# A change to a kernel

A Trainium2 kernel in raw Bass. Each change is traced through the code before it is run; then its result is given, and at the end why.

## The inputs

From the reference program:

~~~python
kernel_name = 'mk_xattn_seq_d2_seqx_r8_9f3199'
~~~

The reference program's inputs, by name, type and shape:

~~~text
x: float32 [32, 128, 128]
ctx_1024: float32 [32, 77, 128]
L0_xattn_ln1_g: float32 [128]
L0_xattn_ln1_b: float32 [128]
L0_xattn_ln2_g: float32 [128]
L0_xattn_ln2_b: float32 [128]
L0_xattn_ln3_g: float32 [128]
L0_xattn_ln3_b: float32 [128]
L0_xattn_a1_wq: float32 [128, 128]
L0_xattn_a1_wk: float32 [128, 128]
L0_xattn_a1_wv: float32 [128, 128]
L0_xattn_a1_wo: float32 [128, 128]
L0_xattn_a1_bo: float32 [128]
L0_xattn_a2_wq: float32 [128, 128]
L0_xattn_a2_wk: float32 [128, 128]
L0_xattn_a2_wv: float32 [128, 128]
L0_xattn_a2_wo: float32 [128, 128]
L0_xattn_a2_bo: float32 [128]
L0_xattn_ff_w1: float32 [128, 1024]
L0_xattn_ff_b1: float32 [1024]
L0_xattn_ff_w2: float32 [512, 128]
L0_xattn_ff_b2: float32 [128]
L0_xattn_d_q1: float32 [1]
L0_xattn_d_k1: float32 [1]
L0_xattn_d_v1: float32 [1]
L0_xattn_d_w1: float32 [1]
L0_xattn_d_q2: float32 [1]
L0_xattn_d_k2: float32 [1]
L0_xattn_d_v2: float32 [1]
L0_xattn_d_w2: float32 [1]
L1_xattn_gq: float32 [128]
L1_xattn_bq: float32 [128]
L1_xattn_gkv: float32 [128]
L1_xattn_bkv: float32 [128]
L1_xattn_Wq: float32 [128, 128]
L1_xattn_Wkv: float32 [128, 256]
L1_xattn_Wproj: float32 [128, 128]
L1_xattn_bproj: float32 [128]
L1_xattn_gm: float32 [128]
L1_xattn_bm: float32 [128]
L1_xattn_W1: float32 [128, 512]
L1_xattn_b1: float32 [512]
L1_xattn_W2: float32 [512, 128]
L1_xattn_b2: float32 [128]
~~~

## The kernel

This version passes the check below. Parts that the changes do not touch are left out, as marked.

~~~python
from contextlib import ExitStack
import concourse.bass as bass
from concourse import mybir
ALU = mybir.AluOpType
ACT = mybir.ActivationFunctionType
AX = mybir.AxisListType
F32 = mybir.dt.float32
BF16 = mybir.dt.bfloat16
P = 128
B = 32
D = 128
M = 77
H = 16
DH = D // H
# ... lines 15 to 21 left out
HU = H // 2
BODY = 8
RING = 8
COLUMNS = ("L0_xattn_ln1_g", "L0_xattn_ln1_b", "L0_xattn_ln2_g", "L0_xattn_ln2_b", "L0_xattn_ln3_g",
           "L0_xattn_ln3_b", "L1_xattn_gq", "L1_xattn_bq", "L1_xattn_gkv", "L1_xattn_bkv",
           "L1_xattn_gm", "L1_xattn_bm")
ROWS = ("L0_xattn_a1_bo", "L0_xattn_a2_bo", "L0_xattn_ff_b2", "L1_xattn_bproj", "L1_xattn_b2")
DELTAS = tuple("L0_xattn_d_" + n for n in ("q1", "k1", "v1", "w1", "q2", "k2", "v2", "w2"))
class Step:
    def __init__(self, total, body, off, reg=None):
        self.total, self.body, self.off, self.reg = total, body, off, reg
    def has(self, lag):
        return self.reg is not None or 0 <= self.off - lag < self.total
    def at(self, lag, div=1, times=1, plus=0):
        k = (self.off - lag) // div * times + plus
        return k if self.reg is None else self.reg * (self.body // div * times) + k
    def mod(self, lag, m):
        return (self.off - lag) % m
# ... lines 40 to 48 left out
def wait(eng, sem, count):
    if not isinstance(count, int) or count > 0:
        eng.wait_ge(sem, count)
class Consts:
    pass
def load_and_constants(nc, ctx, a, sb, sem):
    c = Consts()
    c.x = sb("x_all", [P, B * D], F32)
    c.ident = sb("ident", [P, P], F32)
    c.identb = sb("identb", [P, P], BF16)
    c.col4 = sb("col4", [P, 4], F32)
    c.mask_k = sb("mask_k", [P, 4, P], BF16)
# ... lines 61 to 63 left out
    c.half = sb("minus_half", [P, 4], F32)
    c.eps = sb("eps", [P, 4], F32)
    c.round = sb("round_c", [P, 1], F32)
    c.qmax = sb("qmax_c", [P, 1], F32)
    c.mask_kf = sb("mask_kf", [P, 4, M], F32)
# ... lines 69 to 74 left out
    packed_rows = sb("rows", [3, len(ROWS) * D], F32)
# ... lines 76 to 78 left out
    cols = {n: packed_cols[:, k:k + 1] for k, n in enumerate(COLUMNS)}
    rows = {n: parts[:, k * D:(k + 1) * D] for k, n in enumerate(ROWS)}
# ... lines 81 to 88 left out
    c.wkv = sb("wkv_s", [D, 2 * D], F32)
    c.m1 = sb("m_w1_s", [D, HIDDEN], F32)
    c.m2 = sb("m_w2_s", [P, 4, D], F32)
    c.cols, c.rows, c.mats = cols, rows, mats
    s_load = sem("loaded_small")
    s_x = sem("loaded_x")
    s_w = sem("loaded_weights")
    s_set = sem("pool_set")
    s_dc = sem("dve_constants")
# ... lines 98 to 103 left out
    with nc.Block() as block:
# ... lines 105 to 116 left out
        def _(pool):
            for dst, src in big:
                pool.dma_start(dst, src).then_inc(s_w, 16)
            pool.memset(c.ident[:, :], 0.0).then_inc(s_set, 1)
            pool.memset(c.identb[:, :], 0.0).then_inc(s_set, 1)
# ... lines 122 to 125 left out
            pool.memset(c.half[:, :], -0.5)
            pool.memset(c.eps[:, :], EPS)
            pool.memset(c.round[:, :], ROUND)
            pool.memset(c.qmax[:, :], QMAX)
            pool.wait_ge(s_set, 4)
            for m in (c.ident, c.identb):
                pool.affine_select(out=m[:, :], in_=m[:, :], compare_op=ALU.not_equal, fill=1.0, base=0,
                                   pattern=[[-1, P]], channel_multiplier=1).then_inc(s_set, 1)
            for part in range(2):
                for k, n in enumerate((P, M)):
# ... lines 136 to 138 left out
                    pool.affine_select(out=t, in_=t, compare_op=ALU.not_equal, fill=1.0, base=-HU * part,
                                       pattern=[[-1, HU], [0, n]], channel_multiplier=1).then_inc(s_set, 1)
            pool.wait_ge(s_w, 16 * len(big))
        @block.vector
        def _(dve):
            dve.wait_ge(s_set, 6)
            dve.tensor_reduce(c.col4[:, :], c.ident[:, :].rearrange("p (q h d) -> p h q d", q=4, h=4),
                              AX.XY, ALU.add).then_inc(s_dc, 1)
            dve.wait_ge(s_dc, 1)
            dve.tensor_copy(c.mask_k[:, :, :], c.col4[:, :].unsqueeze(2).to_broadcast([P, 4, P]))
            dve.tensor_copy(c.mask_kf[:, :, :], c.col4[:, :].unsqueeze(2).to_broadcast([P, 4, M]))
# ... lines 150 to 152 left out
            for k in range(2):
                dve.tensor_copy(c.inv_dw[:, k, :], c.inv[:, 4 * k + 3:4 * k + 4].to_broadcast([P, HU]))
            n = 2
            src = packed_rows
            for k in range(3):
                dve.tensor_copy(part[:, :], src[:, :]).then_inc(s_dc, 1)
                dve.wait_ge(s_dc, n + 1)
                if k == 0:
                    dve.tensor_scalar(parts[:, :], part[:, :], c.ident[0:3, 0:1], None, ALU.mult).then_inc(s_dc, 1)
                else:
                    dve.scalar_tensor_tensor(parts[:, :], part[:, :], c.ident[0:3, k:k + 1], parts[:, :],
                                             ALU.mult, ALU.add).then_inc(s_dc, 1)
# ... lines 165 to 168 left out
            for k in range(2):
                dve.tensor_scalar(c.prod[:, 2 * k:2 * k + 1], c.d[:, 4 * k:4 * k + 1],
                                  c.d[:, 4 * k + 1:4 * k + 2], SCALE, ALU.mult, ALU.mult)
                dve.tensor_scalar(c.prod[:, 2 * k + 1:2 * k + 2], c.d[:, 4 * k + 2:4 * k + 3],
                                  c.d[:, 4 * k + 3:4 * k + 4], None, ALU.mult)
    return c
def load_context(sp, context, cst, s_ctx, s_read):
# ... lines 176 to 178 left out
    with sp.Fori(1, B // 4) as i:
        for p in range(2):
            sp.wait_ge(s_read, i * 2 + (p - 1))
            sp.dma_start(cst[:, p, :, :], pairs[bass.ds(i, 1), p].rearrange("a j s d -> (a j) s d"))\
              .then_inc(s_ctx[p], 16)
def quantised_attention(nc, c, context, layer, n_keys, g, b, wq, wk, wv, wo, bo):
    own = n_keys == P
    NK = n_keys
    tag = f"a{layer}_"
# ... lines 188 to 194 stand in the diff
        def sb(name, shape, dt):
            return ctx.enter_context(nc.sbuf_tensor(tag + name, shape, dt))
        def ps(name, shape, dt):
            return ctx.enter_context(nc.psum_tensor(tag + name, shape, dt))
        def sem(name):
            return ctx.enter_context(nc.semaphore(tag + name))
        st6 = sb("stats6", [P, 2, 6], F32)
        mv = sb("mean_var", [P, 2, 2, 2], F32)
        ve = sb("var_eps", [P, 2], F32)
        rstd = sb("rstd", [P, 2, 2], F32)
        hn = sb("normed", [P, 2, D], F32)
        hT = sb("normedT", [P, 2, P], F32)
        cT = sb("ctxT", [P, 2, NK], F32)
        yqk = sb("y_qk", [P, NQ], F32)
        yv = sb("y_v", [NK, 2, 2 * D], F32)
        lqk = sb("low_qk", [P, NQ], BF16)
        lv = sb("low_v", [NK, 2 * D], BF16)
        kint = sb("k_int", [P, 2, NK], BF16)
        qz = sb("q_by_quadrant", [P, 2, 4, 2 * P], BF16)
        kbd = sb("k_by_head", [P, 4, 4, NK], BF16)
        vint = sb("v_int", [NK, 2, 2, D], BF16)
        vbd = sb("v_by_head", [NK, 2, 2, 4, 4, 32], BF16)
        nm = sb("neg_max", [P, 2, HU], F32)
        mhl = sb("neg_max_parts", [P, 2, 2, HU], BF16)
        mTs = sb("neg_maxT", [P, 2, P], BF16)
        E = sb("exp", [P, RING, HU, NE], F32)
        half = sb("half_sums", [P, 2, HU, NE // 2], F32)
        sm = sb("sums", [P, 2, HU], F32)
        ri = sb("inv_sums", [P, 2, HU], F32)
        rr = sb("inv_sums_dw", [P, 2, HU], F32)
        pq = sb("p_int", [P, 2, HU, NK], BF16)
        pT = sb("z_intT", [NK, 2, HU * P], BF16)
        oTs = sb("outT", [P, P], F32)
        cst = sb("ctx_pair", [M, 2, 2, D], F32)
        S = ps("scores", [P, 2, 2, 512], F32)
        pT_ps = ps("pT", [P, HU * P], BF16)
        qk_ps = ps("t_qk", [P, 512], F32)
        y_ps = ps("v_out", [P, 512], F32)
        z_ps = ps("max_o", [P, 512], F32)
        oT_ps = z_ps[:, 0:P]
        mT_ps = z_ps[0:2 * HU, P:P + P // 2].bitcast(BF16)
        s_st6, s_stats, s_ve, s_rstd, s_hn = map(sem, ("stats6", "stats", "vareps", "rstd", "hn"))
        s_T, s_hT, s_proj, s_vp, s_yqk, s_yv = map(sem, ("T", "hT", "proj", "vp", "yqk", "yv"))
        s_low, s_int, s_kv, s_lowv, s_v = map(sem, ("low", "int", "k", "lowv", "v"))
        s_S, s_max, s_mh, s_mhl, s_mT, s_mTs, s_fold, s_exp = map(
            sem, ("scores", "max", "mh", "mhl", "mT", "mTs", "fold", "exp"))
        s_tree, s_sum, s_ri, s_rr, s_norm, s_pq = map(sem, ("tree", "sum", "ri", "rr", "norm", "pq"))
        s_pT, s_z, s_pv, s_oT, s_out, s_res = map(sem, ("pT", "z", "pv", "oT", "out", "res"))
        s_ctx = [sem(f"ctx{p}") for p in range(2)]
        s_zero = sem("zero")
        block = ctx.enter_context(nc.Block())
        @block.sync
# ... lines 247 to 263 stand in the diff
                        if k == 0:
                            wait(dve, s_stats, s.at(0, 4))
                        xk = c.x[:, bass.ds(s.at(0, 4, 2 * D, k * D), D)]
                        dve.bn_stats(st6[:, k, :], xk).then_inc(s_st6, 1)
                    dve.wait_ge(s_st6, s.at(0, 4, 2, 2))
                r8, r11 = s.mod(8, 2), s.mod(11, 2)
                if s.has(8):
# ... lines 271 to 274 left out
                if s.has(0) and s.mod(0, 4) == 0:
                    pp = s.mod(0, 8) // 4
                    dve.bn_aggr(mv[:, pp, 0, :], st6[:, 0, :])
                    dve.bn_aggr(mv[:, pp, 1, :], st6[:, 1, :]).then_inc(s_stats, 1)
                if s.has(11):
                    dve.wait_ge(s_tree, s.at(11, 1, 1, 1))
                    dve.tensor_reduce(sm[:, r11, :], half[:, r11, :, :], AX.X, ALU.add).then_inc(s_sum, 1)
                if s.has(8):
                    dve.wait_ge(s_max, s.at(8, 1, 1, 1))
                    wait(dve, s_mT, s.at(8, 1, 1, -1))
                    dve.tensor_scalar(mhl[:, r8, 0, :], nm[:, r8, :], ROUND512, ROUND512, ALU.add,
# ... lines 286 to 294 left out
                if s.has(6) and s.mod(6, 4) == 0:
                    dve.wait_ge(s_yqk, s.at(6, 4, 1, 1))
                    dve.tensor_scalar(lqk[:, :], yqk[:, :], ROUND, -128.0, ALU.subtract, ALU.max).then_inc(s_low, 1)
                if s.has(11) and s.mod(11, 4) == 0:
                    dve.wait_ge(s_yv, s.at(11, 4, 1, 1))
                    dve.tensor_scalar(lv[:, :], yv[:, s.mod(11, 8) // 4, :], ROUND, -128.0, ALU.subtract,
                                      ALU.max).then_inc(s_lowv, 1)
                if s.has(13):
                    dve.wait_ge(s_norm, s.at(13, 1, 1, 1))
                    wait(dve, s_pT, s.at(13, 1, 1, -1))
                    dve.tensor_scalar(pq[:, s.mod(13, 2), :, :], E[:, s.mod(13, RING), :, 0:NK],
                                      ROUND, ROUND, ALU.add, ALU.subtract).then_inc(s_pq, 1)
                if s.has(1) and s.mod(1, 4) == 0:
                    pp = s.mod(1, 8) // 4
                    dve.wait_ge(s_rstd, s.at(1, 4, 1, 1))
                    wait(dve, s_T, s.at(1, 4))
                    for k in range(2):
                        xk = c.x[:, bass.ds(s.at(1, 4, 2 * D, k * D), D)]
                        last = dve.tensor_scalar(hn[:, k, :], xk, mv[:, pp, k, 0:1], rstd[:, pp, k:k + 1],
                                                 ALU.subtract, ALU.mult)
# ... lines 315 to 322 stand in the diff
                    if s.reg is None and s.off == 6:
# ... lines 324 to 334 stand in the diff
                    wait(dve, s_pv, s.at(11, 4, 4, -4))
                    dve.tensor_scalar(vint[:, pv, :, :].rearrange("p s c -> p (s c)"), lv[:, :], 127.0, None, ALU.min)
                    if s.reg is None and s.off == 11:
                        dve.wait_ge(s_zero, 2)
                    for h in range(4):
                        cols = slice(DH * h, DH * h + DH)
                        last = dve.tensor_scalar(
                            vbd[:, pv, :, :, h, cols],
                            lv[:, :].rearrange("j (s q c) -> j s q c", s=2, q=4)[:, :, :, cols],
                            127.0, -1.0, ALU.min, ALU.mult)
                    last.then_inc(s_v, 1)
            run_steps(dve, step, UNITS, BODY, DEEP, DEEP + 2)
        @block.gpsimd
        def _(pool):
            pool.memset(qz[:, :, :, :].rearrange("p a q t -> p (a q t)"), 0.0).then_inc(s_zero, 1)
            pool.memset(vbd[:, :, :, :, :, :].rearrange("j a s q h c -> j (a s q h c)"), 0.0).then_inc(s_zero, 1)
# ... lines 351 to 354 left out
            def step(s):
                if s.has(10):
# ... lines 357 to 359 left out
                    pool.tensor_tensor(half[:, s.mod(10, 2), :, :], e[:, :, 0:NE // 2], e[:, :, NE // 2:NE],
                                       ALU.add).then_inc(s_tree, 1)
                if s.has(12):
                    pool.wait_ge(s_ri, s.at(12, 1, 1, 1))
                    pool.tensor_tensor(rr[:, s.mod(12, 2), :], ri[:, s.mod(12, 2), :], c.inv_dw[:, layer - 1, :],
                                       ALU.mult).then_inc(s_rr, 1)
                    pool.wait_ge(s_rr, s.at(12, 1, 1, 1))
# ... lines 367 to 375 stand in the diff
                    pool.tensor_tensor(ve[:, :], mv[:, pp, :, 1], c.eps[:, 0:2], ALU.add).then_inc(s_ve, 1)
                    pool.wait_ge(s_ve, s.at(0, 4, 1, 1))
                    wait(pool, s_hn, s.at(0, 4, 1, -1))
                    pool.tensor_tensor(rstd[:, pp, :], ve[:, :], c.half[:, 0:2], ALU.pow).then_inc(s_rstd, 1)
            run_steps(pool, step, UNITS, BODY, DEEP, DEEP + 2)
# ... lines 381 to 395 stand in the diff
                    act.activation(E[:, s.mod(9, RING), :, 0:NK],
                                   S[:, s.mod(9, 2), :, 0:4 * NK].rearrange("p b (h j) -> p b h j", h=4),
                                   ACT.Exp, scale=c_scores).then_inc(s_exp, 1)
                if s.has(3) and s.mod(3, 4) == 0:
                    act.wait_ge(s_T, s.at(3, 4, 1, 1))
                    wait(act, s_vp, s.at(3, 4))
                    act.activation(hT[:, :, :].rearrange("p s t -> p (s t)"), qk_ps[:, 0:2 * P], ACT.Identity,
                                   scale=g[:, 0:1], bias=b[:, 0:1]).then_inc(s_hT, 1)
                    if not own:
                        act.activation(cT[:, :, :].rearrange("p s t -> p (s t)"), qk_ps[:, 2 * P:NQ],
                                       ACT.Copy).then_inc(s_hT, 1)
                if s.has(5) and s.mod(5, 4) == 0:
                    act.wait_ge(s_proj, s.at(5, 4, 1, 1))
                    wait(act, s_low, s.at(5, 4))
                    act.activation(yqk[:, 0:2 * P], qk_ps[:, 0:2 * P], ACT.Identity, scale=inv[:, 0:1],
# ... lines 411 to 421 stand in the diff
                        act.wait_ge(s_zero, 3)
                    act.activation(mTs[0:2 * HU, s.mod(8, 2), :], mT_ps, ACT.Copy).then_inc(s_mTs, 1)
            run_steps(act, step, UNITS, BODY, DEEP, DEEP + 2)
        @block.tensor
        def _(pe):
            keys = hT if own else cT
            def step(s):
                if s.has(9):
                    pe.wait_ge(s_mTs, s.at(9, 1, 1, 1))
                    for k in range(2):
                        last = pe.matmul(S[:, s.mod(9, 2), k, 0:4 * NK], mTs[:, s.mod(9, 2), :],
# ... lines 433 to 458 stand in the diff
                    pp = s.mod(2, 8) // 4
                    if not own:
                        pe.wait_ge(s_ctx[pp], s.at(2, 8, 16, 16))
                    pe.wait_ge(s_hn, s.at(2, 4, 1, 1))
                    wait(pe, s_yqk, s.at(2, 4))
                    for k in range(2):
                        last = pe.transpose(qk_ps[:, k * P:(k + 1) * P], hn[:, k, :], c.ident[:, :])
                    if not own:
                        for k in range(2):
                            o = 2 * P + k * M
                            last = pe.transpose(qk_ps[:, o:o + M], cst[:, pp, k, :], c.ident[0:M, 0:M])
                    last.then_inc(s_T, 1)
                if s.has(4) and s.mod(4, 4) == 0:
                    n = 1 if own else 2
                    pe.wait_ge(s_hT, s.at(4, 4, n, n))
                    pe.matmul(qk_ps[:, 0:2 * P], wq[:, :], hT[:, :, :].rearrange("p s t -> p (s t)"),
                              start=True, stop=True)
# ... lines 476 to 494 stand in the diff
                    seq, hf = s.mod(7, 8) // 2, s.mod(7, 2)
                    for k in range(2):
                        last = pe.matmul(S[:, s.mod(7, 2), k, 0:4 * NK],
                                         qz[:, seq // 2, 2 * hf + k, (seq % 2) * P:(seq % 2) * P + P],
                                         kbd[:, seq, :, :].rearrange("p h j -> p (h j)"),
                                         start=True, stop=False, skip_group_check=True)
                    last.then_inc(s_S, 1)
                if s.has(8):
                    pe.wait_ge(s_mhl, s.at(8, 1, 1, 1))
                    pe.transpose(mT_ps, mhl[:, s.mod(8, 2), :, :].rearrange("p a h -> p (a h)"),
                                 c.identb[:, :]).then_inc(s_mT, 1)
# ... lines 506 to 512 stand in the diff
    bo = c.rows["L1_xattn_bproj"]
    gq, bq, gk, bk = (c.cols["L1_xattn_" + n] for n in ("gq", "bq", "gkv", "bkv"))
    with ExitStack() as ctx:
        def sb(name, shape, dt=F32):
            return ctx.enter_context(nc.sbuf_tensor("f_" + name, shape, dt))
        def ps(name, shape, dt=F32):
            return ctx.enter_context(nc.psum_tensor("f_" + name, shape, dt))
        def sem(name):
            return ctx.enter_context(nc.semaphore("f_" + name))
        cst = sb("ctx_pair", [M, 2, 2, D])
        st6 = sb("stats6", [P, 4, 6])
        mv = sb("mean_var", [P, 2, 4, 2])
        ve = sb("var_eps", [P, 4])
        rstd = sb("rstd", [P, 2, 4])
        hn = sb("normed", [P, 2, D])
        cn = sb("ctx_normed", [M, 2, D])
        hT = sb("normedT", [P, 2 * P])
        cT = sb("ctx_normedT", [P, 2, NK])
        qz = sb("q_by_quadrant", [P, 2, 4, 2 * P])
        kbd = sb("k_by_head", [P, 4, 4, NK])
        vbd = sb("v_by_head", [NK, 2, 2, 4, 4, 32])
        nm = sb("max", [P, HU])
        E = sb("exp", [P, RING, HU, NE])
        half = sb("half_sums", [P, 2, HU, NE // 2])
        sm = sb("sums", [P, 2, HU])
        ri = sb("inv_sums", [P, 2, HU])
        pT = sb("pT", [NK, 2, HU * P])
        oTs = sb("outT", [P, P])
        S = ps("scores", [P, 2, 512])
        pT_ps = ps("pT_ps", [P, HU * P])
        tq_ps = ps("t_qk", [P, 512])
        v_ps = ps("v", [P, 512])
# ... lines 545 to 550 stand in the diff
        s_S, s_max, s_sub, s_exp, s_tree, s_sum, s_ri, s_norm = map(
            sem, ("S", "max", "sub", "exp", "tree", "sum", "ri", "norm"))
        s_pT, s_pTs, s_pv, s_oTs, s_out, s_res = map(sem, ("pT", "pTs", "pv", "oTs", "out", "res"))
        block = ctx.enter_context(nc.Block())
        @block.sync
        def _(sp):
            load_context(sp, context, cst, s_ctx, s_hn)
        @block.gpsimd
        def _(pool):
            pool.memset(qz[:, :, :, :].rearrange("p a q t -> p (a q t)"), 0.0).then_inc(s_zero, 1)
            pool.memset(vbd[:, :, :, :, :, :].rearrange("j a s q h c -> j (a s q h c)"), 0.0).then_inc(s_zero, 1)
            pool.memset(E[:, :, :, NK:NE], 0.0).then_inc(s_zero, 1)
            pool.wait_ge(s_zero, 3)
            def step(s):
                if s.has(9):
                    pool.wait_ge(s_exp, s.at(9, 1, 1, 1))
                    wait(pool, s_sum, s.at(9, 1, 1, -1))
                    e = E[:, s.mod(9, RING), :, :]
                    pool.tensor_tensor(half[:, s.mod(9, 2), :, :], e[:, :, 0:NE // 2], e[:, :, NE // 2:NE],
                                       ALU.add).then_inc(s_tree, 1)
                if s.has(10):
                    pool.wait_ge(s_ri, s.at(10, 1, 1, 1))
                    e = E[:, s.mod(10, RING), :, 0:NK]
                    pool.tensor_tensor(e, e, ri[:, s.mod(10, 2), :].unsqueeze(2).to_broadcast([P, HU, NK]),
                                       ALU.mult).then_inc(s_norm, 1)
# ... lines 576 to 591 stand in the diff
                    pp = s.mod(0, 8) // 4
                    wait(dve, s_stats, s.at(0, 4))
                    dve.wait_ge(s_ctx[pp], s.at(0, 8, 16, 16))
                    for k in range(2):
                        dve.bn_stats(st6[:, k, :], c.x[:, bass.ds(s.at(0, 4, 2 * D, k * D), D)])
                    for k in range(2):
                        last = dve.bn_stats(st6[0:NK, 2 + k, :], cst[:, pp, k, :])
                    last.then_inc(s_st6, 1)
                    dve.wait_ge(s_st6, s.at(0, 4, 1, 1))
                if s.has(7):
# ... lines 602 to 607 stand in the diff
                    dve.tensor_tensor(
                        E[:, s.mod(7, RING), :, 0:NK].rearrange("p (b h) j -> p b h j", b=2), sc,
                        nm[:, :].rearrange("p (b h) -> p b h", b=2).unsqueeze(3).to_broadcast([P, 2, 4, NK]),
                        ALU.subtract).then_inc(s_sub, 1)
                if s.has(9):
                    dve.wait_ge(s_tree, s.at(9, 1, 1, 1))
                    dve.tensor_reduce(sm[:, s.mod(9, 2), :], half[:, s.mod(9, 2), :, :], AX.X,
                                      ALU.add).then_inc(s_sum, 1)
                if s.has(9):
# ... lines 617 to 631 stand in the diff
                    wait(dve, s_T, s.at(1, 4))
                    for k in range(2):
                        dve.tensor_scalar(hn[:, k, :], c.x[:, bass.ds(s.at(1, 4, 2 * D, k * D), D)],
                                          mv[:, pp, k, 0:1], rstd[:, pp, k:k + 1], ALU.subtract, ALU.mult)
                    for k in range(2):
# ... lines 637 to 660 stand in the diff
        @block.scalar
        def _(act):
            def step(s):
                if s.has(13) and s.mod(13, 2) == 1:
                    act.wait_ge(s_pv, s.at(13, 1, 1, 1))
                    wait(act, s_out, s.at(13, 2))
                    act.activation(oTs[:, :], o_ps[:, 0:P], ACT.Copy).then_inc(s_oTs, 1)
                if s.has(8):
                    act.wait_ge(s_sub, s.at(8, 1, 1, 1))
                    e = E[:, s.mod(8, RING), :, 0:NK]
                    act.activation(e, e, ACT.Exp, scale=SCALE).then_inc(s_exp, 1)
                if s.has(3) and s.mod(3, 4) == 0:
                    act.wait_ge(s_T, s.at(3, 4, 1, 1))
                    wait(act, s_vp, s.at(3, 4))
                    act.activation(hT[:, :], tq_ps[:, 0:2 * P], ACT.Identity, scale=gq[:, 0:1], bias=bq[:, 0:1])
                    act.activation(cT[:, :, :].rearrange("p s j -> p (s j)"), tq_ps[:, 2 * P:NQ], ACT.Identity,
                                   scale=gk[:, 0:1], bias=bk[:, 0:1]).then_inc(s_hT, 1)
                if s.has(5) and s.mod(5, 4) == 0:
                    act.wait_ge(s_qk, s.at(5, 4, 1, 1))
                    wait(act, s_S, s.at(5, 4, 4, -4))
                    if s.reg is None and s.off == 5:
                        act.wait_ge(s_zero, 1)
                    for q in range(4):
                        rows = slice(32 * q, 32 * q + 32)
                        last = act.activation(qz[rows, s.mod(5, 8) // 4, q, :], tq_ps[rows, 0:2 * P], ACT.Copy)
                    last.then_inc(s_q, 1)
                if s.has(11):
                    act.wait_ge(s_pT, s.at(11, 1, 1, 1))
                    wait(act, s_pv, s.at(11, 1, 1, -1))
                    act.activation(pT[:, s.mod(11, 2), :], pT_ps[0:NK, :], ACT.Copy).then_inc(s_pTs, 1)
            run_steps(act, step, UNITS, BODY, DEEP, DEEP + 2)
        @block.tensor
        def _(pe):
            def step(s):
                if s.has(12):
                    pe.wait_ge(s_pTs, s.at(12, 1, 1, 1))
                    pe.wait_ge(s_v, s.at(12, 4, 1, 1))
                    if s.mod(12, 2) == 0:
                        wait(pe, s_oTs, s.at(12, 2))
                    seq, hf = s.mod(12, 8) // 2, s.mod(12, 2)
                    for h in range(4):
                        for k in range(2):
                            q = 2 * hf + k
                            last = pe.matmul(o_ps[32 * q:32 * q + 32, 0:P],
                                             vbd[:, seq // 2, seq % 2, q, h, :],
                                             pT[:, s.mod(12, 2), (4 * k + h) * P:(4 * k + h + 1) * P],
                                             start=h == 0, stop=h == 3, skip_group_check=True)
                    last.then_inc(s_pv, 1)
                if s.has(11):
                    pe.wait_ge(s_norm, s.at(11, 1, 1, 1))
                    wait(pe, s_pTs, s.at(11))
                    for h in range(HU):
                        last = pe.transpose(pT_ps[0:NK, h * P:(h + 1) * P], E[:, s.mod(11, RING), h, 0:NK],
                                            c.ident[:, :])
                    last.then_inc(s_pT, 1)
                if s.has(13) and s.mod(13, 2) == 1:
                    pe.wait_ge(s_oTs, s.at(13, 2, 1, 1))
# ... lines 718 to 745 stand in the diff
                        last = pe.matmul(S[:, k, 0:4 * NK],
                                         qz[:, seq // 2, 2 * hf + k, (seq % 2) * P:(seq % 2) * P + P],
# ... lines 748 to 753 stand in the diff
    G = B // 4
    T = 4 * P
    DEEP = 2
    with ExitStack() as ctx:
        def sb(name, shape, dt=F32):
            return ctx.enter_context(nc.sbuf_tensor(tag + name, shape, dt))
        def ps(name, shape, dt=F32):
            return ctx.enter_context(nc.psum_tensor(tag + name, shape, dt))
        def sem(name):
            return ctx.enter_context(nc.semaphore(tag + name))
        st6 = sb("stats6", [P, 4, 6])
        mv = sb("mean_var", [P, 4, 2])
        ve = sb("var_eps", [P, 4])
        rstd = sb("rstd", [P, 4])
        hn = sb("normed", [P, 4, D])
        hT = sb("normedT", [P, T])
        gel = sb("gelu", [P, 2, T])
        U = sb("hidden", [P, 4, T])
# ... lines 772 to 774 left out
        out_ps = ps("out", [P, 4, D])
        s_st6, s_stats, s_ve, s_rstd, s_hn, s_T, s_hT = map(
            sem, ("stats6", "stats", "vareps", "rstd", "hn", "T", "hT"))
        s_h, s_gel, s_U, s_out, s_res, s_store = map(sem, ("h", "gel", "U", "out", "res", "store"))
        s_hid = s_U if gated else s_gel
        block = ctx.enter_context(nc.Block())
        if out is not None:
            @block.sync
            def _(sp):
                groups = out.rearrange("(i s) t d -> i t s d", s=4)
                with sp.Fori(0, G) as i:
                    sp.wait_ge(s_res, i + 1)
                    sp.dma_start(groups[bass.ds(i, 1)].rearrange("a t s d -> (a t) s d"),
                                 c.x[:, bass.ds(i * T, T)].rearrange("p (s d) -> p s d", s=4)).then_inc(s_store, 16)
                sp.wait_ge(s_store, 16 * G)
        @block.gpsimd
        def _(pool):
            def step(s):
                if s.has(0):
                    pool.wait_ge(s_stats, s.at(0, 1, 1, 1))
                    pool.tensor_tensor(ve[:, :], mv[:, :, 1], c.eps[:, :], ALU.add).then_inc(s_ve, 1)
                    pool.wait_ge(s_ve, s.at(0, 1, 1, 1))
                    pool.tensor_tensor(rstd[:, :], ve[:, :], c.half[:, :], ALU.pow).then_inc(s_rstd, 1)
            run_steps(pool, step, G, 1, DEEP, DEEP)
        @block.vector
        def _(dve):
            def step(s):
                if s.has(0):
                    wait(dve, s_stats, s.at(0))
                    for k in range(4):
                        last = dve.bn_stats(st6[:, k, :], c.x[:, bass.ds(s.at(0, 1, T, k * D), D)])
                    last.then_inc(s_st6, 1)
                    dve.wait_ge(s_st6, s.at(0, 1, 1, 1))
                if s.has(2):
                    dve.wait_ge(s_out, s.at(2, 1, 1, 1))
                    xg = c.x[:, bass.ds(s.at(2, 1, T), T)]
                    dve.tensor_tensor(xg, out_ps[:, :, :].rearrange("p s d -> p (s d)"), xg,
                                      ALU.add).then_inc(s_res, 1)
                if s.has(0):
                    for k in range(4):
                        last = dve.bn_aggr(mv[:, k, :], st6[:, k, :])
                    last.then_inc(s_stats, 1)
                    dve.wait_ge(s_rstd, s.at(0, 1, 1, 1))
                    wait(dve, s_T, s.at(0))
# ... lines 819 to 821 left out
                    last.then_inc(s_hn, 1)
                if gated and s.has(1):
                    for m in range(4):
                        dve.wait_ge(s_gel, s.at(1, 1, 4, m + 1))
                        if m == 0:
                            wait(dve, s_out, s.at(1))
                        dve.scalar_tensor_tensor(U[:, m, :], a_ps[:, m % 2, :], b1[:, m:m + 1], gel[:, m % 2, :],
                                                 ALU.add, ALU.mult).then_inc(s_U, 1)
            run_steps(dve, step, G, 1, DEEP, DEEP)
        @block.scalar
        def _(act):
            def step(s):
                if s.has(1):
                    for m in range(4):
                        act.wait_ge(s_h, s.at(1, 1, 4, m + 1))
                        if gated:
                            wait(act, s_U, s.at(1, 1, 4, m - 1))
                            act.activation(gel[:, m % 2, :], g_ps[:, m % 2, :], ACT.Gelu,
                                           bias=b1[:, 4 + m:5 + m]).then_inc(s_gel, 1)
                        else:
                            if m == 0:
                                wait(act, s_out, s.at(1))
                            act.activation(U[:, m, :], a_ps[:, m % 2, :], ACT.Gelu,
                                           bias=b1[:, m:m + 1]).then_inc(s_gel, 1)
                if s.has(0):
                    act.wait_ge(s_T, s.at(0, 1, 1, 1))
                    act.activation(hT[:, :], T_ps[:, :], ACT.Identity, scale=g[:, 0:1],
                                   bias=b[:, 0:1]).then_inc(s_hT, 1)
            run_steps(act, step, G, 1, DEEP, DEEP)
        @block.tensor
        def _(pe):
            def step(s):
# ... lines 854 to 863 left out
                if s.has(0):
                    pe.wait_ge(s_hn, s.at(0, 1, 1, 1))
# ... lines 866 to 868 left out
                    last.then_inc(s_T, 1)
                if s.has(1):
                    wait(pe, s_res, s.at(1))
# ... lines 872 to 877 left out
                    last.then_inc(s_out, 1)
            run_steps(pe, step, G, 1, DEEP, DEEP)
def build(nc, a, out):
    with ExitStack() as ctx:
        def sb(name, shape, dt):
            return ctx.enter_context(nc.sbuf_tensor(name, shape, dt))
        def sem(name):
            return ctx.enter_context(nc.semaphore(name))
        c = load_and_constants(nc, ctx, a, sb, sem)
# ... lines 887 to 915 left out
~~~

## The check

Each version is built for the chip and then run in the instruction-level simulator with its race detector on. The run must end, and the outputs must be finite and agree with the reference within bounds. A version can fail by a data race, a semaphore race, a deadlock, NaN or inf, wrong values, a read of memory that it has not written, or a refusal by the build. The simulator fills memory that was never written with NaN and refuses most reads of bytes that still belong to an earlier tile.

## Change 1, to the kernel above

~~~diff
--- before.py
+++ after.py
@@ -188,7 +188,7 @@
     inv = c.inv[:, 4 * (layer - 1):4 * layer]
     c_scores = c.prod[:, 2 * (layer - 1):2 * (layer - 1) + 1]
     c_out = c.prod[:, 2 * (layer - 1) + 1:2 * layer]
-    DEEP = 17
+    DEEP = 18
     NE = NK + NK % 2
     NQ = 2 * P + 2 * NK
     with ExitStack() as ctx:
@@ -247,17 +247,12 @@
         def _(sp):
             if not own:
                 load_context(sp, context, cst, s_ctx, s_T)
-        def k_by_head(eng, pp):
-            for k in range(2):
-                last = eng.tensor_tensor(kbd[:, 2 * pp + k, :, :], kint[:, k, :].unsqueeze(1).to_broadcast([P, 4, NK]),
-                                         c.mask_k[:, :, 0:NK], ALU.mult)
-            last.then_inc(s_kv, 1)
         @block.vector
         def _(dve):
             def step(s):
-                if s.has(17) and s.mod(17, 2) == 1:
-                    dve.wait_ge(s_out, s.at(17, 2, 1, 1))
-                    xb = c.x[:, bass.ds(s.at(17, 2, D, 0), D)]
+                if s.has(18) and s.mod(18, 2) == 1:
+                    dve.wait_ge(s_out, s.at(18, 2, 1, 1))
+                    xb = c.x[:, bass.ds(s.at(18, 2, D, 0), D)]
                     dve.tensor_tensor(xb, y_ps[:, 0:D], xb, ALU.add).then_inc(s_res, 1)
                 if s.has(0) and s.mod(0, 4) == 0:
                     for k in range(2):
@@ -315,8 +310,6 @@
                     last.then_inc(s_hn, 1)
                 if s.has(6) and s.mod(6, 4) == 0:
                     pp = s.mod(6, 8) // 4
-                    if not own:
-                        wait(dve, s_kv, s.at(6, 4))
                     dve.wait_ge(s_low, s.at(6, 4, 1, 1))
                     dve.tensor_scalar(kint[:, :, :].rearrange("p s j -> p (s j)"), lqk[:, 2 * P:NQ], 127.0, None,
                                       ALU.min).then_inc(s_int, 1)
@@ -324,11 +317,13 @@
                         dve.wait_ge(s_zero, 1)
                     for q in range(4):
                         rows = slice(32 * q, 32 * q + 32)
-                        last = dve.tensor_scalar(qz[rows, pp, q, :], lqk[rows, 0:2 * P], 127.0, None, ALU.min)
-                    last.then_inc(s_int, 1)
-                    if own:
-                        dve.wait_ge(s_int, s.at(6, 4, 2, 2))
-                        k_by_head(dve, pp)
+                        dve.tensor_scalar(qz[rows, pp, q, :], lqk[rows, 0:2 * P], 127.0, None, ALU.min)
+                    dve.wait_ge(s_int, s.at(6, 4, 1, 1))
+                    for k in range(2):
+                        last = dve.tensor_tensor(kbd[:, 2 * pp + k, :, :],
+                                                 kint[:, k, :].unsqueeze(1).to_broadcast([P, 4, NK]),
+                                                 c.mask_k[:, :, 0:NK], ALU.mult)
+                    last.then_inc(s_kv, 1)
                 if s.has(11) and s.mod(11, 4) == 0:
                     pv = s.mod(11, 8) // 4
                     dve.wait_ge(s_lowv, s.at(11, 4, 1, 1))
@@ -367,9 +362,6 @@
                     e = E[:, s.mod(12, RING), :, 0:NK]
                     pool.tensor_tensor(e, e, rr[:, s.mod(12, 2), :].unsqueeze(2).to_broadcast([P, HU, NK]),
                                        ALU.mult).then_inc(s_norm, 1)
-                if not own and s.has(6) and s.mod(6, 4) == 0:
-                    pool.wait_ge(s_int, s.at(6, 4, 2, 2))
-                    k_by_head(pool, s.mod(6, 8) // 4)
                 if s.has(0) and s.mod(0, 4) == 0:
                     pp = s.mod(0, 8) // 4
                     pool.wait_ge(s_stats, s.at(0, 4, 1, 1))
@@ -381,15 +373,20 @@
         @block.scalar
         def _(act):
             def step(s):
+                if s.has(17) and s.mod(17, 2) == 1:
+                    act.wait_ge(s_pv, s.at(17, 1, 1, 1))
+                    wait(act, s_out, s.at(17, 2))
+                    act.activation(oTs[:, :], oT_ps, ACT.Copy, scale=c_out).then_inc(s_oT, 1)
+                if s.has(15):
+                    act.wait_ge(s_pT, s.at(15, 1, 1, 1))
+                    wait(act, s_pv, s.at(15, 1, 1, -1))
+                    act.activation(pT[:, s.mod(15, 2), :], pT_ps[0:NK, :], ACT.Relu, scale=-1.0,
+                                   bias=c.qmax[0:NK, 0:1]).then_inc(s_z, 1)
                 if s.has(5) and s.mod(5, 4) == 0:
                     act.wait_ge(s_vp, s.at(5, 4, 1, 1))
                     wait(act, s_lowv, s.at(5, 4, 1, -1))
                     act.activation(yv[:, s.mod(5, 8) // 4, :], y_ps[0:NK, 0:2 * D], ACT.Identity,
                                    scale=inv[0:NK, 2:3], bias=c.round[0:NK, 0:1]).then_inc(s_yv, 1)
-                if s.has(16) and s.mod(16, 2) == 1:
-                    act.wait_ge(s_pv, s.at(16, 1, 1, 1))
-                    wait(act, s_out, s.at(16, 2))
-                    act.activation(oTs[:, :], oT_ps, ACT.Copy, scale=c_out).then_inc(s_oT, 1)
                 if s.has(9):
                     act.wait_ge(s_fold, s.at(9, 1, 1, 1))
                     wait(act, s_pq, s.at(9, 1, 1, -RING + 1))
@@ -411,11 +408,6 @@
                                    bias=c.round[:, 0:1])
                     act.activation(yqk[:, 2 * P:NQ], qk_ps[:, 2 * P:NQ], ACT.Identity, scale=inv[:, 1:2],
                                    bias=c.round[:, 0:1]).then_inc(s_yqk, 1)
-                if s.has(14):
-                    act.wait_ge(s_pT, s.at(14, 1, 1, 1))
-                    wait(act, s_pv, s.at(14, 1, 1, -1))
-                    act.activation(pT[:, s.mod(14, 2), :], pT_ps[0:NK, :], ACT.Relu, scale=-1.0,
-                                   bias=c.qmax[0:NK, 0:1]).then_inc(s_z, 1)
                 if s.has(8):
                     act.wait_ge(s_mT, s.at(8, 1, 1, 1))
                     if s.reg is None and s.off == 8:
@@ -433,26 +425,19 @@
                                          c.pick[NK][:, k, :, :].rearrange("r h j -> r (h j)"),
                                          start=False, stop=True, skip_group_check=True)
                     last.then_inc(s_fold, 1)
-                if s.has(14):
-                    pe.wait_ge(s_pq, s.at(14, 1, 1, 1))
-                    wait(pe, s_z, s.at(14))
-                    for h in range(HU):
-                        last = pe.transpose(pT_ps[0:NK, h * P:(h + 1) * P], pq[:, s.mod(14, 2), h, :],
-                                            c.identb[:, :])
-                    last.then_inc(s_pT, 1)
-                if s.has(15):
-                    pe.wait_ge(s_z, s.at(15, 1, 1, 1))
-                    pe.wait_ge(s_v, s.at(15, 4, 1, 1))
-                    if s.mod(15, 2) == 0:
-                        wait(pe, s_oT, s.at(15, 2))
-                    seq, hf = s.mod(15, 8) // 2, s.mod(15, 2)
+                if s.has(16):
+                    pe.wait_ge(s_z, s.at(16, 1, 1, 1))
+                    pe.wait_ge(s_v, s.at(16, 4, 1, 1))
+                    if s.mod(16, 2) == 0:
+                        wait(pe, s_oT, s.at(16, 2))
+                    seq, hf = s.mod(16, 8) // 2, s.mod(16, 2)
                     pe.matmul(oT_ps[64 * hf:64 * hf + 64, :], vint[:, seq // 2, seq % 2, 64 * hf:64 * hf + 64],
                               c.full[0:NK, :], start=True, stop=False, skip_group_check=True)
                     for h in range(4):
                         for k in range(2):
                             q = 2 * hf + k
                             last = pe.matmul(oT_ps[32 * q:32 * q + 32, :], vbd[:, seq // 2, seq % 2, q, h, :],
-                                             pT[:, s.mod(15, 2), (4 * k + h) * P:(4 * k + h + 1) * P],
+                                             pT[:, s.mod(16, 2), (4 * k + h) * P:(4 * k + h + 1) * P],
                                              start=False, stop=h == 3, skip_group_check=True)
                     last.then_inc(s_pv, 1)
                 if s.has(2) and s.mod(2, 4) == 0:
@@ -476,19 +461,26 @@
                     pe.matmul(qk_ps[:, 2 * P:NQ], wk[:, :], keys[:, :, :].rearrange("p s t -> p (s t)"),
                               start=True, stop=True).then_inc(s_proj, 1)
                     wait(pe, s_yv, s.at(4, 4))
-                    if s.has(17):
-                        pe.wait_ge(s_res, s.at(16, 2))
+                    if s.has(18):
+                        pe.wait_ge(s_res, s.at(18, 2, 1, 1))
                     for k in range(2):
                         last = pe.matmul(y_ps[0:NK, k * D:(k + 1) * D], keys[:, k, :], wv[:, :],
                                          start=True, stop=True)
                     last.then_inc(s_vp, 1)
-                if s.has(16) and s.mod(16, 2) == 1:
-                    pe.wait_ge(s_oT, s.at(16, 2, 1, 1))
-                    wait(pe, s_res, s.at(16, 2))
+                if s.has(17) and s.mod(17, 2) == 1:
+                    pe.wait_ge(s_oT, s.at(17, 2, 1, 1))
+                    wait(pe, s_res, s.at(17, 2))
                     v_read = s.at(5, 4, 1, 1)
                     pe.wait_ge(s_yv, min(B // 2, v_read) if s.reg is None else v_read)
                     pe.matmul(y_ps[:, 0:D], oTs[:, :], wo[:, :], start=True, stop=False)
                     pe.matmul(y_ps[:, 0:D], c.ones[:, :], bo[:, :], start=False, stop=True).then_inc(s_out, 1)
+                if s.has(14):
+                    pe.wait_ge(s_pq, s.at(14, 1, 1, 1))
+                    wait(pe, s_z, s.at(14))
+                    for h in range(HU):
+                        last = pe.transpose(pT_ps[0:NK, h * P:(h + 1) * P], pq[:, s.mod(14, 2), h, :],
+                                            c.identb[:, :])
+                    last.then_inc(s_pT, 1)
                 if s.has(7):
                     pe.wait_ge(s_kv, s.at(7, 4, 1, 1))
                     wait(pe, s_exp, s.at(7, 1, 1, -1))
@@ -506,7 +498,7 @@
             run_steps(pe, step, UNITS, BODY, DEEP, DEEP + 2)
 def float_attention(nc, c, context):
     NK = M
-    DEEP = 14
+    DEEP = 15
     NE = NK + NK % 2
     NQ = 2 * P + 2 * NK
     wq, wo = c.mats["L1_xattn_Wq"], c.mats["L1_xattn_Wproj"]
@@ -545,6 +537,7 @@
         o_ps = ps("oT", [P, 512])
         out_ps = ps("project", [P, 512])
         s_ctx = [sem(f"ctx{p}") for p in range(2)]
+        s_one = sem("one")
         s_zero, s_st6, s_stats, s_ve, s_rstd, s_hn, s_T, s_hT = map(
             sem, ("zero", "stats6", "stats", "vareps", "rstd", "hn", "T", "hT"))
         s_qk, s_q, s_k, s_vp, s_v = map(sem, ("qk", "q", "k", "vp", "v"))
@@ -576,16 +569,15 @@
                 if s.has(0) and s.mod(0, 4) == 0:
                     pp = s.mod(0, 8) // 4
                     pool.wait_ge(s_stats, s.at(0, 4, 1, 1))
-                    pool.tensor_tensor(ve[:, 0:2], mv[:, pp, 0:2, 1], c.eps[:, 0:2], ALU.add)
-                    pool.tensor_tensor(ve[0:NK, 2:4], mv[0:NK, pp, 2:4, 1], c.eps[0:NK, 0:2], ALU.add).then_inc(s_ve, 1)
+                    pool.tensor_tensor(ve[:, :], mv[:, pp, :, 1], c.eps[:, :], ALU.add).then_inc(s_ve, 1)
                     pool.wait_ge(s_ve, s.at(0, 4, 1, 1))
                     wait(pool, s_hn, s.at(0, 4, 1, -1))
-                    pool.tensor_tensor(rstd[:, pp, 0:2], ve[:, 0:2], c.half[:, 0:2], ALU.pow)
-                    pool.tensor_tensor(rstd[0:NK, pp, 2:4], ve[0:NK, 2:4], c.half[0:NK, 0:2],
-                                       ALU.pow).then_inc(s_rstd, 1)
+                    pool.tensor_tensor(rstd[:, pp, :], ve[:, :], c.half[:, :], ALU.pow).then_inc(s_rstd, 1)
             run_steps(pool, step, UNITS, BODY, DEEP, DEEP + 2)
         @block.vector
         def _(dve):
+            dve.memset(mv[:, :, :, :].rearrange("p a k v -> p (a k v)"), 1.0).then_inc(s_one, 1)
+            dve.wait_ge(s_one, 1)
             def step(s):
                 sc = S[:, :, 0:4 * NK].rearrange("p b (h j) -> p b h j", h=4)
                 if s.has(0) and s.mod(0, 4) == 0:
@@ -602,6 +594,15 @@
                     dve.wait_ge(s_S, s.at(7, 1, 1, 1))
                     dve.tensor_reduce(nm[:, :].rearrange("p (b h) -> p b h", b=2), sc, AX.X,
                                       ALU.max).then_inc(s_max, 1)
+                if s.has(15) and s.mod(15, 2) == 1:
+                    dve.wait_ge(s_out, s.at(15, 2, 1, 1))
+                    xb = c.x[:, bass.ds(s.at(15, 2, D, 0), D)]
+                    dve.tensor_tensor(xb, out_ps[:, 0:D], xb, ALU.add).then_inc(s_res, 1)
+                if s.has(0) and s.mod(0, 4) == 0:
+                    for k in range(4):
+                        rows = slice(0, P if k < 2 else NK)
+                        last = dve.bn_aggr(mv[rows, pp, k, :], st6[rows, k, :])
+                    last.then_inc(s_stats, 1)
                 if s.has(7):
                     dve.wait_ge(s_max, s.at(7, 1, 1, 1))
                     wait(dve, s_pT, s.at(7, 1, 1, -RING + 1))
@@ -617,15 +618,6 @@
                     dve.wait_ge(s_sum, s.at(9, 1, 1, 1))
                     wait(dve, s_norm, s.at(9, 1, 1, -1))
                     dve.reciprocal(ri[:, s.mod(9, 2), :], sm[:, s.mod(9, 2), :]).then_inc(s_ri, 1)
-                if s.has(14) and s.mod(14, 2) == 1:
-                    dve.wait_ge(s_out, s.at(14, 2, 1, 1))
-                    xb = c.x[:, bass.ds(s.at(14, 2, D, 0), D)]
-                    dve.tensor_tensor(xb, out_ps[:, 0:D], xb, ALU.add).then_inc(s_res, 1)
-                if s.has(0) and s.mod(0, 4) == 0:
-                    for k in range(4):
-                        rows = slice(0, P if k < 2 else NK)
-                        last = dve.bn_aggr(mv[rows, pp, k, :], st6[rows, k, :])
-                    last.then_inc(s_stats, 1)
                 if s.has(1) and s.mod(1, 4) == 0:
                     pp = s.mod(1, 8) // 4
                     dve.wait_ge(s_rstd, s.at(1, 4, 1, 1))
@@ -637,24 +629,22 @@
                         last = dve.tensor_scalar(cn[:, k, :], cst[:, pp, k, :], mv[0:NK, pp, 2 + k, 0:1],
                                                  rstd[0:NK, pp, 2 + k:3 + k], ALU.subtract, ALU.mult)
                     last.then_inc(s_hn, 1)
-                if s.has(5) and s.mod(5, 4) == 0:
-                    pp = s.mod(5, 8) // 4
-                    dve.wait_ge(s_q, s.at(5, 4, 1, 1))
-                    for k in range(2):
+                for k in range(2):
+                    if s.has(5 + k) and s.mod(5 + k, 4) == 0:
+                        dve.wait_ge(s_q, s.at(5 + k, 4, 1, 1))
                         o = 2 * P + k * NK
-                        last = dve.tensor_tensor(kbd[:, 2 * pp + k, :, :],
-                                                 tq_ps[:, o:o + NK].unsqueeze(1).to_broadcast([P, 4, NK]),
-                                                 c.mask_kf[:, :, :], ALU.mult)
-                    last.then_inc(s_k, 1)
-                if s.has(9) and s.mod(9, 4) == 0:
-                    dve.wait_ge(s_vp, s.at(9, 4, 1, 1))
-                    wait(dve, s_pv, s.at(9, 4, 4, -4))
-                    if s.reg is None and s.off == 9:
+                        dve.tensor_tensor(kbd[:, s.mod(5 + k, 8) // 2 + k, :, :],
+                                          tq_ps[:, o:o + NK].unsqueeze(1).to_broadcast([P, 4, NK]),
+                                          c.mask_kf[:, :, :], ALU.mult).then_inc(s_k, 1)
+                if s.has(10) and s.mod(10, 4) == 0:
+                    dve.wait_ge(s_vp, s.at(10, 4, 1, 1))
+                    wait(dve, s_pv, s.at(10, 4, 4, -4))
+                    if s.reg is None and s.off == 10:
                         dve.wait_ge(s_zero, 2)
                     for h in range(4):
                         cols = slice(DH * h, DH * h + DH)
                         last = dve.tensor_copy(
-                            vbd[:, s.mod(9, 8) // 4, :, :, h, cols],
+                            vbd[:, s.mod(10, 8) // 4, :, :, h, cols],
                             v_ps[0:NK, 0:2 * D].rearrange("j (s q c) -> j s q c", s=2, q=4)[:, :, :, cols])
                     last.then_inc(s_v, 1)
             run_steps(dve, step, UNITS, BODY, DEEP, DEEP + 2)
@@ -718,28 +708,13 @@
                     wait(pe, s_res, s.at(13, 2))
                     pe.matmul(out_ps[:, 0:D], oTs[:, :], wo[:, :], start=True, stop=False)
                     pe.matmul(out_ps[:, 0:D], c.ones[:, :], bo[:, :], start=False, stop=True).then_inc(s_out, 1)
-                if s.has(2) and s.mod(2, 4) == 0:
-                    pe.wait_ge(s_hn, s.at(2, 4, 1, 1))
-                    wait(pe, s_k, s.at(2, 4))
-                    for k in range(2):
-                        pe.transpose(tq_ps[:, k * P:(k + 1) * P], hn[:, k, :], c.ident[:, :])
-                    for k in range(2):
-                        o = 2 * P + k * NK
-                        last = pe.transpose(tq_ps[:, o:o + NK], cn[:, k, :], c.ident[0:NK, 0:NK])
-                    last.then_inc(s_T, 1)
                 if s.has(4) and s.mod(4, 4) == 0:
                     pe.wait_ge(s_hT, s.at(4, 4, 1, 1))
                     pe.matmul(tq_ps[:, 0:2 * P], wq[:, :], hT[:, :], start=True, stop=True)
                     pe.matmul(tq_ps[:, 2 * P:NQ], c.wkv[:, 0:D], cT[:, :, :].rearrange("p s j -> p (s j)"),
                               start=True, stop=True).then_inc(s_qk, 1)
-                if s.has(6) and s.mod(6, 4) == 0:
-                    wait(pe, s_v, s.at(6, 4))
-                    for k in range(2):
-                        last = pe.matmul(v_ps[0:NK, k * D:(k + 1) * D], cT[:, k, :], c.wkv[:, D:2 * D],
-                                         start=True, stop=True)
-                    last.then_inc(s_vp, 1)
                 if s.has(6):
-                    pe.wait_ge(s_k, s.at(6, 4, 1, 1))
+                    pe.wait_ge(s_k, s.at(6, 2, 1, 1))
                     wait(pe, s_sub, s.at(6))
                     seq, hf = s.mod(6, 8) // 2, s.mod(6, 2)
                     for k in range(2):
@@ -748,6 +723,21 @@
                                          kbd[:, seq, :, :].rearrange("p h j -> p (h j)"),
                                          start=True, stop=True)
                     last.then_inc(s_S, 1)
+                if s.has(2) and s.mod(2, 4) == 0:
+                    pe.wait_ge(s_hn, s.at(2, 4, 1, 1))
+                    wait(pe, s_k, s.at(2, 4, 2))
+                    for k in range(2):
+                        pe.transpose(tq_ps[:, k * P:(k + 1) * P], hn[:, k, :], c.ident[:, :])
+                    for k in range(2):
+                        o = 2 * P + k * NK
+                        last = pe.transpose(tq_ps[:, o:o + NK], cn[:, k, :], c.ident[0:NK, 0:NK])
+                    last.then_inc(s_T, 1)
+                if s.has(6) and s.mod(6, 4) == 0:
+                    wait(pe, s_v, s.at(6, 4))
+                    for k in range(2):
+                        last = pe.matmul(v_ps[0:NK, k * D:(k + 1) * D], cT[:, k, :], c.wkv[:, D:2 * D],
+                                         start=True, stop=True)
+                    last.then_inc(s_vp, 1)
             run_steps(pe, step, UNITS, BODY, DEEP, DEEP + 2)
 def feed_forward(nc, c, gated, g, b, w1, b1, w2, b2, out=None):
     tag = "g_" if gated else "m_"
~~~

### Trace

1. Hunks in the diff's order.
 - quantised_attention `DEEP` 17 to 18.
 - `k_by_head` helper removed; the residual add on the vector engine moves from lag 17 to 18 (`s_out`, `c.x`, `y_ps`, `s_res`).
 - Lag 6, vector: wait on `s_kv` removed; `qz` writes lose their increment; `kbd` is always written by the vector engine; `s_int` counts 1 per group instead of 2.
 - Pool: `kbd` block removed.
 - Scalar: `oTs` copy lag 16 to 17 and `pT` copy lag 14 to 15, both moved to the front of the step.
 - Tensor: PV matmuls lag 15 to 16, out projection lag 16 to 17, transposes of `pq` stay at lag 14 but move later; the guard on the V projection becomes `s.has(18)` with `s_res` at `s.at(18, 2, 1, 1)`.
 - float_attention `DEEP` 14 to 15, new `s_one` and memset of `mv`, whole-width `ve`/`rstd`, `bn_aggr` moved, residual lag 14 to 15, `kbd` split over lags 5 and 6 with `s_k` 2 per group, `vbd` copy lag 9 to 10, tensor blocks reordered.

2. `DEEP`. The largest lag is 18 in one function and 15 in the other, equal to the new `DEEP`. The body of `run_steps` is left out, but the same relation (17 with 17, 14 with 14) held before.

3. `kbd` and `qz`, lag 6. Group g: the `kint` write raises `s_int` to g+1, and `dve.wait_ge(s_int, s.at(6, 4, 1, 1))` asks g+1. At off=6 that is 1, at off=10 it is 2. Pool no longer reads `s_int`. Does the tensor engine still wait for `qz`? It waits for `s_kv` at `s.at(7, 4, 1, 1)`; the increment sits on the last `kbd` multiply, which follows the `qz` writes on the same engine, whose queue the Trainium skill describes as strict FIFO. One wait on `s_int` also stands between. `kint` and `lqk` are now read only by the vector engine, so the removed `s_kv` wait guarded a reader that is gone. Closed.

4. Scalar and tensor lags in quantised attention. `pT`: the tensor engine transposes unit u at step u+14, scalar copies at u+15, PV runs at u+16. The transpose at step t waits `s_z` ≥ t-14, satisfied by scalar step t, whose lag-15 block needs `s_pT` only from tensor step t-1. The copy's `wait(act, s_pv, s.at(15, 1, 1, -1))` needs unit u-2, done at tensor step t-1. No cycle.
 `z_ps` holds both `oT_ps` and `mT_ps` in one bank. Can the scalar read of `oT_ps` at step t meet the tensor write of `mT_ps` at step t-1? Scalar step t-1 ends with `act.wait_ge(s_mT, ...)` for that same write, so the read comes later. The write of step t comes after the lag-17 wait on `s_oT`, when t is even. Closed.
 `vbd`/`vint`: the vector engine at off=19 (g=2) waits `s_pv` ≥ 4; unit 3 runs at tensor step 19, in the second block of that step, whose inputs come from scalar step 18. Closed.

5. `y_ps`, first trips. The out projection runs where off-17 is odd: off=18 gives `s_out`=1, off=20 gives `s_out`=2, off=22 gives 3. The vector engine adds where off-18 is odd: off=19 waits `s_out` ≥ (1)//2+1 = 1 and makes `s_res`=1; off=21 waits `s_out` ≥ 2 and makes `s_res`=2.
 The V projection runs where off-4 is a multiple of 4: 4, 8, 12, 16, 20. `s.has(18)` first holds at off=20.

6. Is the wait at off=20 met? `pe.wait_ge(s_res, s.at(18, 2, 1, 1))` asks (20-18)//2 + 1 = 2. `s_res`=2 needs the vector step 21, which needs `s_out`=2. That increment belongs to the out projection of tensor step 20, off-17 = 3. In the tensor step the lag-4 block stands before `if s.has(17) and s.mod(17, 2) == 1:`. So the tensor engine waits in step 20 for an instruction that it issues later in step 20.
 Check against the old version: at off=20 it asked `s.at(16, 2)` = 2, and projections then ran at off=17 and 19, so two had been issued. The old constant does not disagree with this counting; only off=18 has run in the new one.
 No other instruction shown raises `s_res` in this function. The wait cannot be met.
 The count does not depend on the loop form: with a register, `s.at` adds the same amount to both the needed and the produced counts, and later steps 24, 28 have the same offset of one.

7. Is step 20 reached? Step 18 projection: `v_read` = (18-5)//4+1 = 4, and the V groups issued at 4, 8, 12, 16 are read by scalar steps 5, 9, 13, 17, so `s_yv`=4. `wait(pe, s_res, s.at(17, 2))` is 0. `s_oT` ≥ 1 comes from scalar step 18, which waits `s_pv` ≥ 2, unit 1, at tensor step 17. Reached. At step 20 the earlier blocks also pass: lag 9 and lag 16 need scalar steps 19 and 20, lag 2 does not run since 18 is not a multiple of 4.

8. A second suspicion on `y_ps`. At off=20 the projection asks `s_yv` ≥ (15)//4+1 = 4, while the V projection of group 4 issued just before it would be read by scalar step 21 as `s_yv`=5. The shift to even steps broke this wait: the projection would overwrite unread V values. It is a real overlap in the code, but it stands after the wait that never ends, so it is not executed.

9. float_attention, briefly. `mv` is filled with 1.0 on all partitions before `bn_aggr`, so the whole-width `ve` reads written bytes; `s_one` orders the memset. The `pp` used by the moved `bn_aggr` is still the one set in the lag-0 block, after the wait on `s_st6`.
 `kbd` index at lag 5+k: `s.mod(5 + k, 8) // 2 + k` gives 0,1 then 2,3. `s_k` is 2g+1 and 2g+2; the scores of unit u ask u//2+1, and the transposes of group g ask 2g, met at vector step 4g+2, which needs tensor step 4g+1 at most. The scalar wait on `s_S` ahead of `s_q` covers reuse of `kbd`. Closed.

10. Weighing. The tensor engine's wait in step 20 of the first quantised attention is certain on every schedule: it needs `s_res`=2 while only one projection was issued. The `y_ps` overlap of step 8 lies behind it. Nothing found before off=20 is a race. The forecast is a hang, with the tensor engine waiting on `s_res` and the vector engine on `s_out`.

Verdict before the run: it deadlocks (chance of passing: 3 in 100).

### Result

The version deadlocked.

~~~text
DeadlockException: Deadlock detected!
simulate(): machine quiescent with 14 timeline(s) still parked — deadlock:
  Core 0: PE waits for DVE, DVE waits for PE.
  The program has branches, so an instruction said to be still to come may never run.
  Core 0: PE is stuck at I-2063 (Matmult, kernel.py:467): a1_res (Sem140) is 1 and must be >= 2. DVE I-491 (TensorTensor, kernel.py:256) would add 1, but comes 1 instruction after I-8927, where DVE is stuck; 14 more instructions would add to it.
  Core 0: DVE is stuck at I-8927 (FusedRegOps, just before kernel.py:256): a1_out (Sem139) is 1 and must be >= 2. PE I-2071 (Matmult, kernel.py:476) would add 1, but comes 5 instructions after I-2063, where PE is stuck; 14 more instructions would add to it.
  Core 0: ACT is stuck at I-1459 (Activation, kernel.py:415): a1_mT (Sem125) is 12 and must be >= 13. PE I-2093 (Matmult, kernel.py:496) would add 1, but comes 20 instructions after I-2063, where PE is stuck; 19 more instructions would add to it.
  Core 0: SP is stuck at I-2975 (EventSemaphore, just before kernel.py:178): barrier_Pool_Activation_PE_DVE_SP_release (Sem97) is 0 and must be >= 1. PL I-2978 (EventSemaphore, just before kernel.py:344) would add 4, but comes 101 instructions after I-1151, where PL is stuck; 4 more instr
~~~

## Trying a fix

Step 6 found it: PE at I-2063 wants a1_res 2 while DVE at I-8927 wants a1_out 2, five PE instructions later. Moving the lag-17 projection ahead of the lag-4 block supplies that increment. It also cures step 8's overlap, where `v_read` omitted the group just issued.

~~~diff
--- before.py
+++ after.py
@@ -454,4 +454,11 @@
                             last = pe.transpose(qk_ps[:, o:o + M], cst[:, pp, k, :], c.ident[0:M, 0:M])
                     last.then_inc(s_T, 1)
+                if s.has(17) and s.mod(17, 2) == 1:
+                    pe.wait_ge(s_oT, s.at(17, 2, 1, 1))
+                    wait(pe, s_res, s.at(17, 2))
+                    v_read = s.at(5, 4, 1, 1)
+                    pe.wait_ge(s_yv, min(B // 2, v_read) if s.reg is None else v_read)
+                    pe.matmul(y_ps[:, 0:D], oTs[:, :], wo[:, :], start=True, stop=False)
+                    pe.matmul(y_ps[:, 0:D], c.ones[:, :], bo[:, :], start=False, stop=True).then_inc(s_out, 1)
                 if s.has(4) and s.mod(4, 4) == 0:
                     n = 1 if own else 2
@@ -468,11 +475,4 @@
                                          start=True, stop=True)
                     last.then_inc(s_vp, 1)
-                if s.has(17) and s.mod(17, 2) == 1:
-                    pe.wait_ge(s_oT, s.at(17, 2, 1, 1))
-                    wait(pe, s_res, s.at(17, 2))
-                    v_read = s.at(5, 4, 1, 1)
-                    pe.wait_ge(s_yv, min(B // 2, v_read) if s.reg is None else v_read)
-                    pe.matmul(y_ps[:, 0:D], oTs[:, :], wo[:, :], start=True, stop=False)
-                    pe.matmul(y_ps[:, 0:D], c.ones[:, :], bo[:, :], start=False, stop=True).then_inc(s_out, 1)
                 if s.has(14):
                     pe.wait_ge(s_pq, s.at(14, 1, 1, 1))
~~~

At step 20 the projection asks `s_yv` 4, already reached, and raises `s_out` to 2. DVE step 21 can then raise `s_res` to 2, and the V projection proceeds. At step 22 `v_read` is 5, covering the new V group. The new risk is that DVE must finish step 20 before PE's later blocks of step 20; its printed waits need only PE step 19. Left-out DVE waits and faults hidden in float_attention remain the doubt. Chance of passing: 87 in 100.

The patched version passed the check.

The run confirms that the block order was the fault and that no left-out wait closes another cycle. float_attention ran to the end within this check, though none of its hunks was tested alone; nothing was run on a chip. The patch cures both the wait and the `y_ps` overlap, and keeps every lag of the change. In steps where both blocks run, the lag-4 matmuls now come after the projection and its waits on `s_res` and `s_yv`; the count of `s_oT` that it asks has already been waited for by the lag-16 block of the same step.

## Why change 1 failed

By the code, each engine's stream waits in program order, so a wait can only count increments that do not depend on instructions behind it. Before the change the out projections ran in odd steps and the V projection in even ones: at off=20 both counted projections, of steps 17 and 19, had been issued. A chip would hang too, since the count can never be reached; the Trainium skill's hang page names unsatisfiable waits as a cause.

The trace in hindsight. The forecast was right, and step 6 decided it. Step 8's overlap is real by the printed lines but was not run in the failing version. Step 2 leaned on the left-out body of `run_steps`. The float_attention checks of step 9 were not reached by the first run; the patched version's run went through that function and passed.

To carry over. When a lag shift or a reordering moves a producer relative to a wait on its result, direct or through another engine, recount that wait step by step. Where the producer and the wait share an engine, check that the engine issues the producing instruction before the wait.
